# A change to a kernel

A Trainium2 kernel in raw Bass. Each change is traced through the code before it is run; then its result is given, and at the end why.

## The inputs

From the reference program:

~~~python
kernel_name = 'mk_flamingo_gated_d2_seqx_r4_698d0b'
~~~

The reference program's inputs, by name, type and shape:

~~~text
x: float32 [32, 112, 256]
ctx_768: float32 [32, 375, 192]
g_xattn: float32 [2]
g_ffn: float32 [2]
L0_xattn_Wq: float32 [256, 256]
L0_xattn_Wk: float32 [256, 192]
L0_xattn_Wv: float32 [256, 192]
L0_xattn_Wo: float32 [256, 256]
L0_xattn_bo: float32 [256]
L0_ffn_W: float32 [256, 256]
L0_ffn_b: float32 [256]
L0_ffn_lora_down: float32 [4, 100]
L0_ffn_lora_up: float32 [50, 4]
L0_ffn_down_aux: float32 [100, 256]
L0_ffn_up_aux: float32 [256, 50]
L1_xattn_Wq: float32 [256, 256]
L1_xattn_bq: float32 [256]
L1_xattn_Wk: float32 [192, 256]
L1_xattn_bk: float32 [256]
L1_xattn_Wv: float32 [192, 256]
L1_xattn_bv: float32 [256]
L1_ffn_W_qkv: float32 [256, 768]
L1_ffn_b_qkv: float32 [768]
L1_ffn_W_gate: float32 [256, 8]
L1_ffn_b_gate: float32 [8]
L1_ffn_W_experts: float32 [8, 256, 256]
L1_ffn_b_experts: float32 [8, 256]
~~~

## The kernel

This version passes the check below. Parts that the changes do not touch are left out, as marked.

~~~python
# ... lines 1 to 3 stand in the diff
F32 = mybir.dt.float32
F16 = mybir.dt.float16
U32 = mybir.dt.uint32
ALU = mybir.AluOpType
ACT = mybir.ActivationFunctionType
AX = mybir.AxisListType
P = 128
# ... lines 11 to 16 stand in the diff
class Chain:
    def __init__(self, sem, steps, by=1):
        self.sem, self.steps, self.by = sem, steps.split(), by
    def after(self, step, b):
# ... lines 21 to 27 stand in the diff
    LK = LKP * NKC
    KD = D // P
    H0, HD0 = 4, D // 4
# ... lines 31 to 37 stand in the diff
        def pair(name, shape):
            return sb(name + "_hi", shape, F16), sb(name + "_lo", shape, F16)
        def chain(name, steps, by=1):
            return Chain(ctx.enter_context(nc.semaphore(name)), steps, by)
        def sem(name):
            return ctx.enter_context(nc.semaphore(name))
        quad = ctx.enter_context(nc.psum_tensor("quad", [P, 4, 512], F32))
        bankD, bankC, bankB, bankE = (ctx.enter_context(nc.psum_tensor(f"bank{n}", [P, 512], F32)) for n in "DCBE")
        cst = sb("cst", list(consts.shape))
        ident = cst[:, 0:P]
        keep_hi_row = cst[0:2, P:P + 1]
        parity = cst[:, P + 1:P + 3]
        iota = cst[0:LQ, P + 3:P + 3 + E]
        minus_half = cst[0:LQ, P + 3 + E:P + 4 + E]
        c16 = sb("c16", list(consts16.shape), F16)
# ... lines 53 to 59 stand in the diff
        brow = sb("brow", [LQ, 3, D])
        gbrow = sb("gbrow", [LQ, 3, D])
        WQ, WK, WV, WO, WF = range(5)
        lin = sb("lin", [P, 5, KD, D])
        lin_hi, lin_lo = pair("linw", [P, 5, KD, D])
        wv1 = sb("wv1", [P, KD, D + 1])
# ... lines 66 to 70 left out
        l1q, l1k = sb("l1q", [P, KD, D]), sb("l1k", [P, KD, DN])
# ... lines 72 to 79 left out
        stack_h = sb("stack_h", [2, NST], F16)
        stack = sb("stack", [P, NST], F16)
        b_A = stack[:, 0:DN]
        b_qk = stack[:, DN:DN + NQK]
# ... lines 84 to 94 stand in the diff
        xin, xg = sb("xin", [LQ, D]), sb("xg", [LQ, D])
        x1, x1g = sb("x1", [LQ, D]), sb("x1g", [LQ, D])
# ... lines 97 to 109 left out
        qp_hi, qp_lo = pair("qp", [P, KD, LQ])
        mx1, m1h = sb("mx1", [LQ, 1]), sb("m1h", [P, LQ], F16)
        p1T = sb("p1T", [LKP, NKC, LQ])
        z = sb("z", [P, KD, LQ])
# ... lines 114 to 126 stand in the diff
                                  "experts_loaded")]
# ... lines 128 to 134 stand in the diff
        vps = chain("vps", "ps copy")
        ln = [chain(f"ln{n}", "stats mean_var var_eps rstd xn") for n in range(4)]
        xTs = [chain(f"xT{n}s", "ps hi lo") for n in range(4)]
        xg_s, x1g_s, x2g_s, acc_s = (chain(n, "sum") for n in ("xg_s", "x1g_s", "x2g_s", "acc_s"))
        qs = chain("qs", "ps hi lo")
        sh0 = [chain(f"sh0_{g}", "ps max") for g in range(2)]
        mt0 = chain("mt0", "ps copy")
        st0 = [chain(f"st0_{g}", "ps exp") for g in range(2)]
        pv0 = chain("pv0", "ps recip norm")
        ot_s = chain("ot_s", "ps hi lo")
        wo_s = chain("wo_s", "ps x1")
        f0_s = chain("f0_s", "ps x2")
        qps = chain("qps", "ps hi lo")
        sh1 = chain("sh1", "ps max")
        mt1 = chain("mt1", "ps copy")
        st1 = chain("st1", "ps exp")
        zs = chain("zs", "ps copy")
# ... lines 152 to 165 stand in the diff
        def at(i):
            return [i - s if 0 <= i - s < NB else None for s in range(4)]
# ... lines 168 to 175 left out
        def _(sp):
            sp.dma_start(cst[:], consts).then_inc(loads[0], DMA)
# ... lines 178 to 183 stand in the diff
                    sp.wait_ge(ctT[1].sem, ctT[1].after("lo", b - 1))
                sp.dma_start(ctf[:], ctx_T[b]).then_inc(ct_in.sem, DMA)
            def load_ctx_n(c):
                if past(c - 1):
                    sp.wait_ge(zs.sem, zs.after("ps", c - 1))
                sp.dma_start(ctn[:], ctx_n[c]).then_inc(cn_in.sem, DMA)
            def load_x(b):
                if past(b - 1):
                    sp.wait_ge(xg_s.sem, xg_s.after("sum", b - 1))
                    sp.wait_ge(ln[0].sem, ln[0].after("xn", b - 1))
                sp.dma_start(xin[:], x[b]).then_inc(x_in.sem, DMA)
            def copy_B_to_C(b):
                sp.wait_ge(copyAB.sem, copyAB.after("c", b))
# ... lines 197 to 209 stand in the diff
                sp.dma_start(out[d], xout[:]).then_inc(stored.sem, DMA)
            load_ctx_T(0)
            sp.dma_start(lin[:], w_lin).then_inc(loads[1], DMA)
            for t, w in ((ldT, lora_downT), (dax, down_aux), (luT, lora_upT), (uaT, up_auxT)):
                sp.dma_start(t[:], w).then_inc(loads[2], DMA)
            for t, w in ((l1q, w_l1qT), (l1k, w_l1kT), (l1b, b_l1q), (wv1, w_l1v)):
                sp.dma_start(t[:], w).then_inc(loads[3], DMA)
            for t, w in ((wqk, w_qk), (wvg, w_vg), (bex, b_exp)):
# ... lines 218 to 223 stand in the diff
                if C: load_ctx_n(c)
                if A and more: load_ctx_T(a + 1)
# ... lines 226 to 234 left out
            if past(NB - 1):
                sp.wait_ge(stored.sem, stored.after("c", NB - 1))
        @block.tensor
        def _(pe):
            mm = pe.matmul
            def group(o, terms):
                for n, (w, m) in enumerate(terms):
                    last = mm(o, w, m, start=(n == 0), stop=(n == len(terms) - 1))
                return last
            def three(wh, wl, mh, ml):
                return [(wh, mh), (wh, ml), (wl, mh)]
            pe.wait_ge(loads[2], 4 * DMA)
            mm(quad[0:RANK, 0, 0:D], ldT[:], dax[:], start=True, stop=True).then_inc(prep_pe, 1)
            pe.wait_ge(prep, 1)
            mm(quad[0:UDIM, 1, 0:D], luT[:], t1[:], start=True, stop=True).then_inc(prep_pe, 1)
            pe.wait_ge(prep, 2)
            for c in range(KD):
                last = mm(quad[:, 2, c * D:(c + 1) * D], t2[:, c * P:(c + 1) * P], uaT[:], start=True, stop=True)
            last.then_inc(prep_pe, 1)
            pe.wait_ge(loads[3], 4 * DMA)
            for m in range(KD):
                group((quad[:, 3, 0:DN], bankD[:, 0:DN])[m], [(l1q[:, c, m * P:(m + 1) * P], l1k[:, c, :]) for c in range(KD)])
# ... lines 257 to 263 stand in the diff
                terms = [(wh[:, 0], xh), (wh[:, 0], xl), (wl[:, 0], xh), (wh[:, 1], xs), (wl[:, 1], xs)]
                return terms if stationary_w else [(m, w) for w, m in terms]
            def project_k(a):
                pe.wait_ge(ctT[0].sem, ctT[0].after("lo", a))
                pe.wait_ge(ctT[1].sem, ctT[1].after("lo", a))
                if past(a - 1):
                    pe.wait_ge(st0[0].sem, st0[0].after("exp", a - 1))
                for m in range(KD):
                    last = group(quad[:, m, 0:LK], kv_terms(WK, slice(m * P, (m + 1) * P), slice(0, LK), True))
                last.then_inc(kps.sem, 1)
            def project_v(a):
                if past(a - 1):
                    pe.wait_ge(st0[1].sem, st0[1].after("exp", a - 1))
                for c in range(NKC):
                    last = group(quad[0:LKP, 2 + c // 2, c % 2 * D:(c % 2 + 1) * D],
                                 kv_terms(WV, slice(0, D), slice(c * LKP, (c + 1) * LKP), False))
                last.then_inc(vps.sem, 1)
            def norm_T(n, b, bank, free, step, fb):
# ... lines 282 to 284 left out
                for c in range(KD):
                    last = pe.transpose(bank[:, c * LQ:(c + 1) * LQ], xn[n][:, c * P:(c + 1) * P], ident[0:LQ, 0:LQ])
                last.then_inc(xTs[n].sem, 1)
            def project_q(b):
                pe.wait_ge(xTs[0].sem, xTs[0].after("lo", b))
                h, l = xT[0]
                for m in range(KD):
                    cols = slice(m * P, (m + 1) * P)
                    last = group(bankB[:, m * LQ:(m + 1) * LQ], [t for c in range(KD) for t in three(
                        lin_hi[:, WQ, c, cols], lin_lo[:, WQ, c, cols], h[:, c, :], l[:, c, :])])
                last.then_inc(qs.sem, 1)
            def scores0(b):
                pe.wait_ge(qs.sem, qs.after("hi", b))
                pe.wait_ge(kps.sem, kps.after("lo", b))
                pe.wait_ge(vps.sem, vps.after("copy", b))
                if past(b - 3):
                    pe.wait_ge(cb_s.sem, cb_s.after("sum", b - 3))
                for h in range(H0):
                    r, c = slice(h % 2 * HD0, h % 2 * HD0 + HD0), h // 2
                    last = mm(quad[0:LQ, h, 0:LK], q_hi[r, c, :], k_hi[r, c, :], start=True, stop=True)
# ... lines 305 to 309 left out
                pe.wait_ge(qs.sem, qs.after("lo", b))
                pe.transpose(bankB[:, 0:LQ], mx0[:], ident[0:LQ, 0:LQ]).then_inc(mt0.sem, 1)
            def scores0_T(g, b):
                pe.wait_ge(mt0.sem, mt0.after("copy", b))
                for c in ((0, 1), (2,))[g]:
                    keys = slice(c * LKP, (c + 1) * LKP)
                    for j in range(2):
                        for n in range(4):
                            for r in range(2):
# ... lines 319 to 322 left out
                                last = mm(quad[0:LKP, 2 * g + r, o:o + LQ], w, m, start=(n == 0), stop=(n == 3))
                last.then_inc(st0[g].sem, 1)
            def values0(b):
                pe.wait_ge(st0[0].sem, st0[0].after("exp", b))
                pe.wait_ge(st0[1].sem, st0[1].after("exp", b))
                for h in range(H0):
                    last = group(bankB[0:LQ, h * (HD0 + 1):(h + 1) * (HD0 + 1)],
                                 [(p0T[:, h % 2, c, h // 2, :], v0[:, c, h, :]) for c in range(NKC)])
                last.then_inc(pv0.sem, 1)
            def out0_T(b):
                pe.wait_ge(pv0.sem, pv0.after("norm", b))
                for c in range(KD):
                    last = pe.transpose(bankB[:, c * LQ:(c + 1) * LQ], o0[:, c * P:(c + 1) * P], ident[0:LQ, 0:LQ])
                last.then_inc(ot_s.sem, 1)
            def project_o(b):
                pe.wait_ge(ot_s.sem, ot_s.after("lo", b))
                group(bankB[0:LQ, 0:D], [t for c in range(KD) for t in three(
                    oT_hi[:, c, :], oT_lo[:, c, :], lin_hi[:, WO, c, :], lin_lo[:, WO, c, :])]).then_inc(wo_s.sem, 1)
            def ffn0(c_):
                pe.wait_ge(xTs[1].sem, xTs[1].after("lo", c_))
# ... lines 343 to 345 left out
            def query_keys(c_):
                pe.wait_ge(xTs[2].sem, xTs[2].after("lo", c_))
                h, l = xT[2]
                for m in range(KD):
                    cols = slice(m * P, (m + 1) * P)
                    last = group(bankC[:, m * LQ:(m + 1) * LQ], [t for c in range(KD) for t in three(
                        A_hi[:, c, cols], A_lo[:, c, cols], h[:, c, :], l[:, c, :])] + [(b_A[:, cols], ones16)])
# ... lines 353 to 373 stand in the diff
                pe.wait_ge(cn_in.sem, cn_in.after("c", c_))
                for m in range(KD):
                    last = group(bankC[:, m * LQ:(m + 1) * LQ],
                                 [(ctn[:, c, m * P:(m + 1) * P], p1T[:, c, :]) for c in range(NKC)])
# ... lines 378 to 385 stand in the diff
                for m in range(4):
                    cols = slice(m * P, (m + 1) * P)
                    last = group(bankD[:, m * LQ:(m + 1) * LQ], [t for c in range(KD) for t in three(
                        wqk_hi[:, c, cols], wqk_lo[:, c, cols], h[:, c, :], l[:, c, :])] + [(b_qk[:, cols], ones16)])
                last.then_inc(qk_s.sem, 1)
            def project_vg(d):
                pe.wait_ge(xTs[3].sem, xTs[3].after("lo", d))
# ... lines 393 to 395 left out
                group(bankE[0:LQ, 0:NVG], [t for c in range(KD) for t in three(
                    h[:, c, :], l[:, c, :], wvg_hi[:, c, :], wvg_lo[:, c, :])] + [(ones16, b_vg)]).then_inc(vg_s.sem, 1)
            def scores2(d, a, b):
                pe.wait_ge(qk_s.sem, qk_s.after("khi", d))
                if a is not None:
                    pe.wait_ge(kps.sem, kps.after("lo", a))
                    pe.wait_ge(vps.sem, vps.after("copy", a))
                elif b is not None:
                    pe.wait_ge(st0[0].sem, st0[0].after("exp", b))
                    pe.wait_ge(st0[1].sem, st0[1].after("exp", b))
                else:
                    pe.wait_ge(cb_s.sem, cb_s.after("sum", d - 1))
                for i in range(4):
                    for n in range(4):
                        r = slice(32 * n, 32 * n + 32)
                        last = mm(quad[0:LQ, n, i * LQ:(i + 1) * LQ], q2_hi[r, i // 2, i % 2, :], k2_hi[r, i // 2, :],
                                  start=True, stop=True)
                last.then_inc(sh2.sem, 1)
            def max2_T(d):
                pe.wait_ge(sh2.sem, sh2.after("max_b", d))
                pe.wait_ge(qk_s.sem, qk_s.after("klo", d))
                pe.transpose(bankD[:, 0:LQ], mx2[:], ident[0:LQ, 0:LQ]).then_inc(mt2.sem, 1)
            def scores2_T(d):
                pe.wait_ge(mt2.sem, mt2.after("copy", d))
                for c in range(KD):
                    for t in range(3):
                        for n in range(4):
                            r = slice(32 * n, 32 * n + 32)
                            mm(quad[0:LQ, n, c * 2 * LQ:(c + 1) * 2 * LQ], (k2_hi, k2_hi, k2_lo)[t][r, c, :],
                               (q2_hi, q2_lo, q2_hi)[t][r, c].rearrange("p s q -> p (s q)"), start=(t == 0), stop=False)
                    for i in (2 * c, 2 * c + 1):
                        for n in range(4):
# ... lines 428 to 437 stand in the diff
                cols = slice(2 * j, 2 * j + 2)
                group(bankE[0:LQ, 0:2 * D], [t for c in range(KD) for t in three(
# ... lines 440 to 459 stand in the diff
                if C: norm_T(1, c, bankC, o1_s, "x3", c - 1)
                if DD: norm_T(3, d, bankD, cT_s, "copy", d - 1)
# ... lines 462 to 489 left out
                if DD: values2(d)
                if DD: expert_bias(d)
# ... lines 492 to 498 stand in the diff
                if past(fb):
                    act.wait_ge(free.sem, free.after(fstep, fb))
                act.activation(dst, src, ACT.Copy, scale=scale).then_inc(ch.sem, 1)
            def cols(bank, k, w, rows=P):
                return bank[0:rows, 0:k * w].rearrange("p (k w) -> p k w", k=k)
# ... lines 504 to 511 left out
            def exp0(g, b):
                act.wait_ge(st0[g].sem, st0[g].after("ps", b))
                if past(b - 1):
                    act.wait_ge(pv0.sem, pv0.after("ps", b - 1))
                cs = (slice(0, 2), slice(2, 3))[g]
                w = (4, 2)[g] * LQ
                act.activation(p0T[:, :, cs].rearrange("p r c j q -> p r (c j q)"), quad[0:LKP, 2 * g:2 * g + 2, 0:w],
# ... lines 519 to 524 stand in the diff
                act.wait_ge(st1.sem, st1.after("ps", c))
                if past(c - 1):
                    act.wait_ge(zs.sem, zs.after("ps", c - 1))
                act.activation(p1T[:], cols(bankC, NKC, LQ, LKP), ACT.Exp, scale=SX ** -2).then_inc(st1.sem, 1)
            def sums1_copy(c):
                hi(zs, "ps", c, z[:], cols(bankC, KD, LQ), 1.0, o1_s, "ps", c - 1)
# ... lines 531 to 537 stand in the diff
                act.activation(k2_hi[:], bankD[:, 2 * LQ:4 * LQ].rearrange("p (k w) -> p k w", k=KD), ACT.Copy,
                               scale=1 / SW).then_inc(qk_s.sem, 1)
            def v2_copy(d):
# ... lines 541 to 548 stand in the diff
                    act.wait_ge(gate_s.sem, gate_s.after("recip", d - 1))
# ... lines 550 to 562 stand in the diff
                for n in range(2):
                    e = 2 * j + n
# ... lines 565 to 570 left out
            def body(a, b, c, d):
                A, B, C, DD = (v is not None for v in (a, b, c, d))
# ... lines 573 to 575 left out
                if B: hi(qs, "ps", b, q_hi[:], cols(bankB, KD, LQ), 1 / SW, st0[1], "ps", b - 1)
                if DD: qk_hi(d)
                if DD: v2_copy(d)
# ... lines 579 to 584 stand in the diff
                if B: exp0(1, b)
                if C: max1_copy(c)
                if DD: weigh_experts(1, d)
# ... lines 588 to 599 left out
        def _(dve):
            ts, stt, tt = dve.tensor_scalar, dve.scalar_tensor_tensor, dve.tensor_tensor
            done = [0]
            def prepared(ins):
                ins.then_inc(prep, 1)
                done[0] += 1
                dve.wait_ge(prep, done[0])
# ... lines 607 to 613 left out
            dve.wait_ge(loads[1], DMA)
# ... lines 615 to 617 left out
            dve.wait_ge(prep_pe, 4)
            for m in range(KD):
# ... lines 620 to 632 stand in the diff
            for n, s in enumerate((1 / (SX * SW), 1 / (SX * SW), 1.0, 1 / (SX * SW), 1.0)):
                prepared(ts(gsc[:, n:n + 1], th[:, min(n, 3):min(n, 3) + 1], s, None, ALU.mult))
# ... lines 635 to 637 left out
            def cols(bank, k, w, rows=P):
                return bank[0:rows, 0:k * w].rearrange("p (k w) -> p k w", k=k)
            def lo(ch, b, dst, src, scale, dst_hi, free, fstep, fb):
                dve.wait_ge(ch.sem, ch.after("hi", b))
                if past(fb):
                    dve.wait_ge(free.sem, free.after(fstep, fb))
                stt(dst, src, scale, dst_hi, ALU.mult, ALU.subtract).then_inc(ch.sem, 1)
# ... lines 645 to 656 left out
                    dve.wait_ge(xTs[n].sem, xTs[n].after("ps", b - 1))
# ... lines 658 to 667 left out
                dve.wait_ge(sh0[g].sem, sh0[g].after("ps", b))
                if past(b - 1):
                    dve.wait_ge(mt0.sem, mt0.after("ps", b - 1))
# ... lines 671 to 674 left out
                dve.wait_ge(pv0.sem, pv0.after("ps", b))
# ... lines 676 to 678 left out
                    dve.wait_ge(ot_s.sem, ot_s.after("ps", b - 1))
# ... lines 680 to 683 left out
            def residual(ch, step, b, dst, bank, gate, base, base_s, frees):
                dve.wait_ge(ch.sem, ch.after("gated" if ch is o1_s else "ps", b))
# ... lines 686 to 689 left out
                stt(dst[:], bank[0:LQ, 0:D], gate, base[:], ALU.mult, ALU.add).then_inc(ch.sem, 1)
            def max1(c):
                dve.wait_ge(sh1.sem, sh1.after("ps", c))
                if past(c - 1):
                    dve.wait_ge(mt1.sem, mt1.after("ps", c - 1))
                dve.tensor_reduce(mx1[:], bankC[0:LQ, 0:LK], AX.X, ALU.max).then_inc(sh1.sem, 1)
            def recip1(c):
                dve.wait_ge(o1_s.sem, o1_s.after("ps", c))
                dve.reciprocal(rr1[:], bankC[0:LQ, D:D + 1]).then_inc(o1_s.sem, 1)
                dve.wait_ge(o1_s.sem, o1_s.after("recip", c))
                ts(gr1[:], rr1[:], gsc[:, 2:3], None, ALU.mult).then_inc(o1_s.sem, 1)
# ... lines 701 to 713 stand in the diff
                    dve.wait_ge(vg_s.sem, vg_s.after("negmax", d - 1))
                dve.tensor_reduce(mg[:], bankE[0:LQ, D:D + E], AX.X, ALU.max).then_inc(vg_s.sem, 1)
                dve.wait_ge(vg_s.sem, vg_s.after("max", d))
                if past(d - 1):
                    dve.wait_ge(vg_s.sem, vg_s.after("exp", d - 1))
                ts(ng[:], mg[:], -1 / (SX * SW), None, ALU.mult).then_inc(vg_s.sem, 1)
            def gate_max(d):
                dve.wait_ge(vg_s.sem, vg_s.after("exp", d))
                if past(d - 1):
                    dve.wait_ge(gate_s.sem, gate_s.after("pick1", d - 1))
                dve.nop(nofuse=True)
                dve.max(top[:], eg[:]).then_inc(gate_s.sem, 1)
            def gate_index(d):
                dve.wait_ge(gate_s.sem, gate_s.after("top", d))
                dve.nop(nofuse=True)
                dve.max_index(topi[:], top[:], eg[:]).then_inc(gate_s.sem, 1)
            def gate_indexf(d):
                dve.wait_ge(gate_s.sem, gate_s.after("index", d))
                dve.tensor_copy(topf[:], topi[:, 0:2]).then_inc(gate_s.sem, 1)
            def gate_pick(d):
                dve.wait_ge(gate_s.sem, gate_s.after("indexf", d))
                if past(d - 1):
                    dve.wait_ge(gate_s.sem, gate_s.after("comb", d - 1))
                ts(pick0[:], iota, topf[:, 0:1], top[:, 0:1], ALU.is_equal, ALU.mult).then_inc(gate_s.sem, 1)
                ts(pick1[:], iota, topf[:, 1:2], top[:, 1:2], ALU.is_equal, ALU.mult).then_inc(gate_s.sem, 1)
            def gate_combine(d):
                dve.wait_ge(gate_s.sem, gate_s.after("pick1", d))
                if past(d - 1):
                    dve.wait_ge(gate_s.sem, gate_s.after("scaled", d - 1))
                tt(comb[:], pick0[:], pick1[:], ALU.add).then_inc(gate_s.sem, 1)
                dve.reciprocal(rsg[:], sg[:]).then_inc(gate_s.sem, 1)
            def gate_weights(d):
# ... lines 746 to 757 stand in the diff
                    dve.wait_ge(mt2.sem, mt2.after("ps", d - 1))
                for g in range(2):
                    dve.tensor_reduce(mx2[:].rearrange("p (n w) -> p n w", n=4)[:, 2 * g:2 * g + 2, 0:4],
                                      quad[0:LQ, 2 * g:2 * g + 2, 0:4 * LQ].rearrange("p n (i k) -> p n i k", i=4),
                                      AX.X, ALU.max).then_inc(sh2.sem, 1)
            def norm2(d):
                pv = quad[0:LQ, 0, 0:H1 * (HD1 + 1)].rearrange("p (h e) -> p h e", h=H1)
                dve.wait_ge(pv2.sem, pv2.after("ps", d))
                dve.reciprocal(rec2[:].rearrange("p (h o) -> p h o", o=1), pv[:, :, HD1:HD1 + 1]).then_inc(pv2.sem, 1)
                dve.wait_ge(pv2.sem, pv2.after("recip", d))
                if past(d - 1):
                    dve.wait_ge(fin.sem, fin.after("sum", d - 1))
                tt(o2[:].rearrange("p (h e) -> p h e", h=H1), pv[:, :, 0:HD1],
                   rec2[:].rearrange("p (h o) -> p h o", o=1).broadcast_to([LQ, H1, HD1]), ALU.mult)\
                    .then_inc(pv2.sem, 1)
            def combine_copy(d):
# ... lines 774 to 780 stand in the diff
                stt(o2[:], o2[:], gsc[:, 3 + 1:3 + 2], quad[0:LQ, 1, 0:D], ALU.mult, ALU.add).then_inc(cb_s.sem, 1)
            def xT_lo(n, b, bank, free, fstep):
                lo(xTs[n], b, xT[n][1][:], cols(bank, KD, LQ), SX, xT[n][0][:], free, fstep, b - 1)
            def body(a, b, c, d):
                A, B, C, DD = (v is not None for v in (a, b, c, d))
# ... lines 786 to 790 left out
                if C: stats(2, x2, f0_s, "x2", c)
                if C: mean_var(2, c)
                if C: normalise(2, x2, c)
                if B: max0(0, b)
# ... lines 795 to 800 stand in the diff
                if DD: gate_max(d)
                if DD: gate_index(d)
# ... lines 803 to 820 left out
                if C: normalise(3, x3, c)
                if B: residual(wo_s, "x1", b, x1, bankB, gsc[:, 0:1], xg, xg_s, [(ln[1], "xn"), (x1g_s, "sum")])
                if B: stats(1, x1, wo_s, "x1", b)
# ... lines 824 to 829 stand in the diff
        @block.gpsimd
        def _(pool):
            pool.memset(stack[:], 0.0).then_inc(prep_pool, 1)
# ... lines 833 to 843 stand in the diff
                pool.nop(nofuse=True)
                pool.tensor_scalar(ln_ve[n][:], ln_mv[n][:, 1:2], EPS, None, ALU.add).then_inc(ln[n].sem, 1)
# ... lines 846 to 852 left out
            def ctxT_hi(n, a):
# ... lines 854 to 856 left out
                    pool.wait_ge(vps.sem, vps.after("ps", a - 1))
                pool.nop(nofuse=True)
                pool.tensor_scalar(kvA[:, 2 * n, :], ctf[:, n, :], SX, 0.0, ALU.mult, ALU.add).then_inc(ctT[n].sem, 1)
            def start_sum(d):
                pool.wait_ge(o1_s.sem, o1_s.after("x3", d))
# ... lines 862 to 879 left out
            def body(a, b, c, d):
                A, B, C, DD = (v is not None for v in (a, b, c, d))
# ... lines 882 to 891 left out
                if C: rstd(3, c)
                if B: rstd(1, b)
                if B: add_bias(x1g, x1, 1, x1g_s, b, wo_s, "x1", f0_s, "x2")
# ... lines 895 to 902 stand in the diff
           L1_xattn_Wk, L1_xattn_bk, L1_xattn_Wv, L1_xattn_bv, L1_ffn_W_qkv, L1_ffn_b_qkv, L1_ffn_W_gate,
           L1_ffn_b_gate, L1_ffn_W_experts, L1_ffn_b_experts):
    import numpy as np
# ... lines 906 to 908 left out
    B, LQ, D = x.shape
    LK, DK = ctx_768.shape[1:]
    T = 128
# ... lines 912 to 916 left out
    ctx_T = np.concatenate([ctx, ctx[:, :, T:DK]], axis=2).transpose(0, 2, 1).reshape(B, 2, T, LK).transpose(0, 2, 1, 3)
    ctx_n = np.zeros((B, LK, 2 * T), np.float32)
    ctx_n[:, :, :DK] = ctx
    ctx_n[:, :, DK] = 1.0
    ctx_n = ctx_n.reshape(B, 3, LK // 3, 2 * T).transpose(0, 2, 1, 3)
    E = L1_ffn_W_gate.shape[1]
    consts = np.zeros((T, T + 4 + E), np.float32)
    consts[:, :T] = np.eye(T)
    consts[1, T] = -1.0
# ... lines 926 to 928 left out
    consts[:, T + 3 + E] = -0.5
    LKP = LK // 3
    ones16 = np.zeros((T, LQ), np.float16)
# ... lines 932 to 955 stand in the diff
                                                 np.asarray(L1_xattn_bv)]), (LQ, 3, D))),
        "w_lin": f(np.stack([rows(a["wq"].T), dup(a["wk"].T), dup(a["wv"].T), rows(a["wo"].T), rows(a["wf"].T)], axis=1)),
        "lora_downT": f(np.asarray(L0_ffn_lora_down).T), "down_aux": f(L0_ffn_down_aux),
# ... lines 959 to 961 left out
        "w_l1kT": f(rows(l1kT)),
        "b_l1q": f(np.repeat(np.asarray(L1_xattn_bq).reshape(2, T).T[:, :, None], 2, axis=2)),
        "w_qk": f(rows(a["wqkv"][:, :2 * D])),
# ... lines 965 to 971 stand in the diff
            for n, v in arrays.items()}
    out = nc.dram_tensor("out_x", _OUT[0], F32, kind="ExternalOutput").ap()
    flamingo_kernel(nc, out=out, **args)
    r = run_bass_kernel_spmd(nc, [{"in_" + n: v for n, v in arrays.items()}], core_ids=[0])
    return r.results[0]["out_x"]
~~~

## The check

Each version is built for the chip and then run in the instruction-level simulator with its race detector on. The run must end, and the outputs must be finite and agree with the reference within bounds. A version can fail by a data race, a semaphore race, a deadlock, NaN or inf, wrong values, a read of memory that it has not written, or a refusal by the build. The simulator fills memory that was never written with NaN and refuses most reads of bytes that still belong to an earlier tile.

## Change 1, to the kernel above

~~~diff
--- before.py
+++ after.py
@@ -1,3 +1,4 @@
+import math
 from contextlib import ExitStack
 import concourse.bass as bass
 from concourse import mybir
@@ -11,6 +12,7 @@
 SX = 16.0
 SW = 256.0
 SM = 1024.0
+SHIFT2 = math.log(16) * 4 * SX ** 2
 EPS = 1e-5
 DMA = 16
 PEEL = 4
@@ -21,7 +23,7 @@
         return b * (self.by * len(self.steps)) + self.by * (self.steps.index(step) + 1)
 def past(b):
     return not (isinstance(b, int) and b < 0)
-def flamingo_kernel(nc, x, ctx_T, ctx_n, consts, consts16, gates, bias_rows, w_lin, lora_downT, down_aux, lora_upT, up_auxT,
+def flamingo_kernel(nc, x, ctx_T, ctx_n, consts, consts16, k_init, gates, bias_rows, w_lin, lora_downT, down_aux, lora_upT, up_auxT,
                     w_l1v, w_l1qT, w_l1kT, b_l1q, w_qk, w_vg, b_stack, w_exp, b_exp, out):
     NB, LQ, D = x.shape
     _, LKP, NKC, DN = ctx_n.shape
@@ -31,7 +33,6 @@
     H1, HD1 = 16, D // 16
     E = w_exp.shape[2]
     NG = 4
-    DA = 193
     with ExitStack() as ctx:
         def sb(name, shape, dt=F32):
             return ctx.enter_context(nc.sbuf_tensor(name, shape, dt))
@@ -53,7 +54,6 @@
         ones16 = c16[:, 0:LQ]
         sel2 = c16[:, LQ:5 * LQ].rearrange("p (i k) -> p i k", i=4)
         sel0 = c16[:, 5 * LQ:5 * LQ + 2 * LKP].rearrange("p (j k) -> p j k", j=2)
-        sel1 = c16[:, 5 * LQ + 2 * LKP:5 * LQ + 3 * LKP]
         gate_in = sb("gate_in", [LQ, 4])
         th = sb("th", [LQ, 4])
         gsc = sb("gsc", [LQ, 6])
@@ -84,11 +84,12 @@
         b_vg = stack[:, DN + NQK:NST]
         wex = sb("wex", [P, KD, E, D])
         wex_hi, wex_lo = pair("wexs", [P, KD, E, D])
-        bex = sb("bex", [E, D])
+        bex = sb("bex", [P, D])
+        bex16 = sb("bex16", [P, D], F16)
         ctf = sb("ctf", [P, KD, LK])
         kvA, kvB = sb("kvA", [P, 3, LK], F16), sb("kvB", [P, 3, LK], F16)
         kc0 = sb("kc0", [P, 2, LK], F16)
-        kc1_hi, kc1_lo = pair("kc1", [P, LK])
+        kcA, kcB, kcm = (sb(n, [P, LK], F16) for n in ("kcA", "kcB", "kcm"))
         ctn = sb("ctn", [LKP, NKC, DN])
         k_hi, k_lo = pair("k", [P, KD, LK])
         v0 = sb("v0", [LKP, NKC, H0, HD0 + 1])
@@ -114,13 +115,14 @@
         rr1, gr1 = sb("rr1", [LQ, 1]), sb("gr1", [LQ, 1])
         q2_hi, q2_lo = pair("q2", [P, KD, 2, LQ])
         k2_hi, k2_lo = pair("k2", [P, KD, LQ])
-        v2 = sb("v2", [LQ, H1, HD1 + 1])
+        v2_hi, v2_lo = pair("v2", [LQ, H1, HD1 + 1])
         mg, ng, eg, sg = sb("mg", [LQ, 1]), sb("ng", [LQ, 1]), sb("eg", [LQ, E]), sb("sg", [LQ, 1])
         top, topi, topf = sb("top", [LQ, 8]), sb("topi", [LQ, 8], U32), sb("topf", [LQ, 2])
         pick0, pick1, comb = sb("pick0", [LQ, E]), sb("pick1", [LQ, E]), sb("comb", [LQ, E])
-        rsg, cgS, cgb, cT = sb("rsg", [LQ, 1]), sb("cgS", [LQ, E]), sb("cgb", [LQ, E]), sb("cT", [E, LQ])
+        rsg, cgS, cgb, cT = sb("rsg", [LQ, 1]), sb("cgS", [LQ, E]), sb("cgb", [LQ, P]), sb("cT", [P, LQ], F16)
         mx2, m2h = sb("mx2", [LQ, P]), sb("m2h", [P, LQ], F16)
         p2T = sb("p2T", [LQ, 4, 4, LQ])
+        p2_hi, p2_lo = pair("p2", [LQ, 4, 4, P])
         rec2, o2 = sb("rec2", [LQ, H1]), sb("o2", [LQ, D])
         part = sb("part", [LQ, E, D])
         loads = [sem(n) for n in ("consts_loaded", "linear_loaded", "lora_loaded", "layer1_loaded", "ffn1_loaded",
@@ -128,7 +130,7 @@
         prep, prep_pe, prep_act, prep_pool = sem("prep_dve"), sem("prep_pe"), sem("prep_act"), sem("prep_pool")
         ct_in, cn_in, x_in = chain("ct_in", "c", DMA), chain("cn_in", "c", DMA), chain("x_in", "x", DMA)
         copyAB = chain("copyAB", "c", DMA)
-        copyBC = chain("copyBC", "c0 hi lo", DMA)
+        copyBC = chain("copyBC", "c0 a_hi a_lo b m", DMA)
         stored = chain("stored", "c", DMA)
         ctT = [chain(f"ctT{n}", "hi lo") for n in range(2)]
         kps = chain("kps", "ps hi lo")
@@ -152,14 +154,15 @@
         o1_s = chain("o1_s", "ps recip gated x3")
         qk_s = chain("qk_s", "ps qhi khi qlo klo")
         vg_s = chain("vg_s", "ps v max negmax exp")
+        v2_s = chain("v2_s", "lo")
         gate_s = chain("gate_s", "top index indexf pick0 pick1 comb recip bias scaled")
         sh2 = chain("sh2", "ps max_a max_b")
         mt2 = chain("mt2", "ps copy")
-        st2 = chain("st2", "ps exp_a exp_b")
+        st2 = [chain(f"st2_{g}", ("ps hi exp lo", "hi exp lo")[g]) for g in range(2)]
         pv2 = chain("pv2", "ps recip norm")
         moe = [chain(f"moe{j}", "ps even odd") for j in range(NG)]
         moe_sum = [chain(f"moe_sum{j}", "even odd") for j in range(NG)]
-        cT_s = chain("cT_s", "ps copy")
+        cT_s = chain("cT_s", "ps hi copy")
         cb_s = chain("cb_s", "ps sum")
         fin = chain("fin", "sum")
         block = ctx.enter_context(nc.Block())
@@ -178,6 +181,8 @@
             sp.dma_start(c16[:], consts16).then_inc(loads[0], DMA)
             sp.dma_start(gate_in[:], gates).then_inc(loads[0], DMA)
             sp.dma_start(brow[:], bias_rows).then_inc(loads[0], DMA)
+            for n, t in enumerate((kcA, kcB, kcm)):
+                sp.dma_start(t[:], k_init[:, n, :]).then_inc(loads[0], DMA)
             def load_ctx_T(b):
                 if past(b - 1):
                     sp.wait_ge(ctT[0].sem, ctT[0].after("lo", b - 1))
@@ -197,13 +202,15 @@
                 if past(b - 1):
                     sp.wait_ge(st1.sem, st1.after("ps", b - 1))
                 sp.dma_start(kc0[:], kvB[:, 0:2, :]).then_inc(copyBC.sem, DMA)
-                sp.dma_start(kc1_hi[0:64, :], kvB[0:64, 2, :]).then_inc(copyBC.sem, DMA)
-                sp.dma_start(kc1_lo[0:64, :], kvB[64:P, 2, :]).then_inc(copyBC.sem, DMA)
+                sp.dma_start(kcA[0:64, :], kvB[0:64, 2, :]).then_inc(copyBC.sem, DMA)
+                sp.dma_start(kcA[64:P - 1, :], kvB[65:P, 2, :]).then_inc(copyBC.sem, DMA)
+                sp.dma_start(kcB[0:64, :], kvB[0:64, 2, :]).then_inc(copyBC.sem, DMA)
+                sp.dma_start(kcm[32:33, :], kvB[64:65, 2, :]).then_inc(copyBC.sem, DMA)
             def copy_A_to_B(a):
                 sp.wait_ge(ctT[0].sem, ctT[0].after("lo", a))
                 sp.wait_ge(ctT[1].sem, ctT[1].after("lo", a))
                 if past(a - 1):
-                    sp.wait_ge(copyBC.sem, copyBC.after("lo", a - 1))
+                    sp.wait_ge(copyBC.sem, copyBC.after("m", a - 1))
                 sp.dma_start(kvB[:], kvA[:]).then_inc(copyAB.sem, DMA)
             def store(d):
                 sp.wait_ge(fin.sem, fin.after("sum", d))
@@ -218,6 +225,7 @@
                 sp.dma_start(t[:], w).then_inc(loads[4], DMA)
             sp.dma_start(stack_f[:, DN:NST], b_stack).then_inc(loads[4], DMA)
             sp.dma_start(wex[:], w_exp).then_inc(loads[5], DMA)
+            sp.wait_ge(loads[0], 7 * DMA)
             def body(a, b, c, d, more):
                 A, B, C, DD = (v is not None for v in (a, b, c, d))
                 if A: load_x(a)
@@ -257,7 +265,7 @@
             group(bankC[0:2, 0:DN], [(l1b[:, c, :], l1k[:, c, :]) for c in range(KD)]).then_inc(prep_pe, 1)
             pe.wait_ge(prep, PREP)
             pe.wait_ge(prep_pool, POOL_PREP)
-            pe.wait_ge(loads[0], 4 * DMA)
+            pe.wait_ge(loads[0], 7 * DMA)
             def kv_terms(w, cols, keys, stationary_w):
                 wh, wl = lin_hi[:, w, :, cols], lin_lo[:, w, :, cols]
                 xh, xl, xs = kvA[:, 0, keys], kvA[:, 1, keys], kvA[:, 2, keys]
@@ -353,21 +361,18 @@
                 last.then_inc(qps.sem, 1)
             def scores1(c_):
                 pe.wait_ge(qps.sem, qps.after("lo", c_))
-                pe.wait_ge(copyBC.sem, copyBC.after("lo", c_))
-                R = slice(0, DA - P)
-                group(bankC[0:LQ, 0:LK], [(qp_hi[:, 0, :], kc0[:, 0, :]), (qp_hi[R, 1, :], kc1_hi[R, :])]).then_inc(sh1.sem, 1)
+                pe.wait_ge(copyBC.sem, copyBC.after("m", c_))
+                group(bankC[0:LQ, 0:LK], [(qp_hi[:, 0, :], kc0[:, 0, :]), (qp_hi[:, 1, :], kcA[:])]).then_inc(sh1.sem, 1)
             def max1_T(c_):
                 pe.wait_ge(sh1.sem, sh1.after("max", c_))
                 pe.transpose(bankC[0:1, 0:LQ], mx1[:], ident[0:LQ, 0:LQ]).then_inc(mt1.sem, 1)
             def scores1_T(c_):
                 pe.wait_ge(mt1.sem, mt1.after("copy", c_))
-                R, R64 = slice(0, DA - P), slice(0, 64)
                 for c in range(NKC):
                     keys = slice(c * LKP, (c + 1) * LKP)
                     last = group(bankC[0:LKP, c * LQ:(c + 1) * LQ], [
                         (kc0[:, 0, keys], qp_hi[:, 0, :]), (kc0[:, 0, keys], qp_lo[:, 0, :]), (kc0[:, 1, keys], qp_hi[:, 0, :]),
-                        (kc1_hi[R, keys], qp_hi[R, 1, :]), (kc1_hi[R, keys], qp_lo[R, 1, :]),
-                        (kc1_lo[R64, keys], qp_hi[R64, 1, :]), (sel1, m1h[:])])
+                        (kcA[:, keys], qp_hi[:, 1, :]), (kcB[:, keys], qp_lo[:, 1, :]), (kcm[:, keys], m1h[:])])
                 last.then_inc(st1.sem, 1)
             def sums1(c_):
                 pe.wait_ge(st1.sem, st1.after("exp", c_))
@@ -378,8 +383,7 @@
                 last.then_inc(zs.sem, 1)
             def out1(c_):
                 pe.wait_ge(zs.sem, zs.after("copy", c_))
-                R = slice(0, DA - P)
-                group(bankC[0:LQ, 0:D + 1], [(z[:, 0, :], wv1[:, 0, :]), (z[R, 1, :], wv1[R, 1, :])]).then_inc(o1_s.sem, 1)
+                group(bankC[0:LQ, 0:D + 1], [(z[:, c, :], wv1[:, c, :]) for c in range(KD)]).then_inc(o1_s.sem, 1)
             def project_qk(d):
                 pe.wait_ge(xTs[3].sem, xTs[3].after("lo", d))
                 h, l = xT[3]
@@ -428,10 +432,11 @@
                             r = slice(32 * n, 32 * n + 32)
                             last = mm(quad[0:LQ, n, i * LQ:(i + 1) * LQ], sel2[r, i, :], m2h[r, :], start=False,
                                       stop=(i % 2 == 1))
-                last.then_inc(st2.sem, 1)
+                last.then_inc(st2[0].sem, 1)
             def experts(j, d):
                 if j == 0:
                     pe.wait_ge(vg_s.sem, vg_s.after("exp", d))
+                    pe.wait_ge(v2_s.sem, v2_s.after("lo", d))
                 else:
                     pe.wait_ge(moe[j - 1].sem, moe[j - 1].after("odd", d))
                 h, l = xT[3]
@@ -440,20 +445,22 @@
                     h[:, c, :], l[:, c, :], wex_hi[:, c, cols].rearrange("p e n -> p (e n)"),
                     wex_lo[:, c, cols].rearrange("p e n -> p (e n)"))]).then_inc(moe[j].sem, 1)
             def values2(d):
-                pe.wait_ge(st2.sem, st2.after("exp_b", d))
+                pe.wait_ge(st2[0].sem, st2[0].after("lo", d))
+                pe.wait_ge(st2[1].sem, st2[1].after("lo", d))
+                pe.wait_ge(v2_s.sem, v2_s.after("lo", d))
                 for h in range(H1):
                     c, n, s = h // 8, h % 8 // 2, h % 2
-                    last = mm(quad[0:LQ, 0, h * (HD1 + 1):(h + 1) * (HD1 + 1)], p2T[:, n, 2 * c + s, :], v2[:, h, :],
-                              start=True, stop=True)
+                    last = group(quad[:, 0, h * (HD1 + 1):(h + 1) * (HD1 + 1)], three(
+                        p2_hi[:, n, 2 * c + s, :], p2_lo[:, n, 2 * c + s, :], v2_hi[:, h, :], v2_lo[:, h, :]))
                 last.then_inc(pv2.sem, 1)
             def combine_T(d):
                 pe.wait_ge(gate_s.sem, gate_s.after("bias", d))
                 pe.wait_ge(mt2.sem, mt2.after("copy", d))
-                pe.transpose(bankD[0:E, 0:LQ], cgb[:], ident[0:LQ, 0:LQ]).then_inc(cT_s.sem, 1)
+                pe.transpose(bankD[:, 0:LQ], cgb[:], ident[0:LQ, 0:LQ]).then_inc(cT_s.sem, 1)
             def expert_bias(d):
                 pe.wait_ge(cT_s.sem, cT_s.after("copy", d))
-                pe.wait_ge(st2.sem, st2.after("exp_b", d))
-                mm(quad[0:LQ, 1, 0:D], cT[:], bex[:], start=True, stop=True).then_inc(cb_s.sem, 1)
+                pe.wait_ge(st2[1].sem, st2[1].after("exp", d))
+                mm(quad[0:LQ, 1, 0:D], cT[:], bex16[:], start=True, stop=True).then_inc(cb_s.sem, 1)
             def body(a, b, c, d):
                 A, B, C, DD = (v is not None for v in (a, b, c, d))
                 if B: norm_T(0, b, bankB, wo_s, "x1", b - 1)
@@ -492,7 +499,7 @@
             iterations(pe, body)
         @block.scalar
         def _(act):
-            act.wait_ge(loads[0], 4 * DMA)
+            act.wait_ge(loads[0], 7 * DMA)
             act.activation(th[:], gate_in[:], ACT.Tanh).then_inc(prep_act, 1)
             def hi(ch, step, b, dst, src, scale, free, fstep, fb):
                 act.wait_ge(ch.sem, ch.after(step, b))
@@ -519,6 +526,11 @@
                                ACT.Exp, scale=HD0 ** -0.5 / SX ** 2).then_inc(st0[g].sem, 1)
             def out0_hi(b):
                 hi(ot_s, "ps", b, oT_hi[:], cols(bankB, KD, LQ), SX, wo_s, "ps", b - 1)
+            def qp_first(c):
+                act.wait_ge(qps.sem, qps.after("ps", c))
+                if past(c - 1):
+                    act.wait_ge(st1.sem, st1.after("ps", c - 1))
+                act.activation(m1h[32:33, :], bankC[0:1, LQ:2 * LQ], ACT.Copy, scale=1 / SW)
             def max1_copy(c):
                 hi(mt1, "ps", c, m1h[0:1, :], bankC[0:1, 0:LQ], 1 / SM, st1, "ps", c - 1)
             def exp1(c):
@@ -531,7 +543,7 @@
             def qk_hi(d):
                 act.wait_ge(qk_s.sem, qk_s.after("ps", d))
                 if past(d - 1):
-                    act.wait_ge(st2.sem, st2.after("ps", d - 1))
+                    act.wait_ge(st2[0].sem, st2[0].after("ps", d - 1))
                 for s in range(2):
                     last = act.activation(q2_hi[:, :, s, :], cols(bankD, KD, LQ), ACT.Identity, scale=parity[:, s:s + 1])
                 last.then_inc(qk_s.sem, 1)
@@ -541,8 +553,8 @@
                 act.wait_ge(vg_s.sem, vg_s.after("ps", d))
                 if past(d - 1):
                     act.wait_ge(pv2.sem, pv2.after("ps", d - 1))
-                act.activation(v2[:, :, 0:HD1], bankE[0:LQ, 0:D].rearrange("p (h e) -> p h e", h=H1), ACT.Copy,
-                               scale=1 / (SX * SW)).then_inc(vg_s.sem, 1)
+                act.activation(v2_hi[:, :, 0:HD1], bankE[0:LQ, 0:D].rearrange("p (h e) -> p h e", h=H1), ACT.Copy,
+                               scale=1 / SW).then_inc(vg_s.sem, 1)
             def gate_exp(d):
                 act.wait_ge(vg_s.sem, vg_s.after("negmax", d))
                 if past(d - 1):
@@ -550,13 +562,17 @@
                 act.activation(eg[:], bankE[0:LQ, D:D + E], ACT.Exp, bias=ng[:], scale=1 / (SX * SW), accum_out=sg[:])\
                     .then_inc(vg_s.sem, 1)
             def max2_copy(d):
-                hi(mt2, "ps", d, m2h[:], bankD[:, 0:LQ], 1 / SM, st2, "ps", d - 1)
+                hi(mt2, "ps", d, m2h[:], bankD[:, 0:LQ], 1 / SM, st2[0], "ps", d - 1)
             def exp2(g, d):
-                act.wait_ge(st2.sem, st2.after("ps", d))
+                act.wait_ge(st2[0].sem, st2[0].after("ps", d))
                 if past(d - 1):
                     act.wait_ge(pv2.sem, pv2.after("ps", d - 1))
+                ps = quad[0:LQ, 2 * g:2 * g + 2, 0:4 * LQ].rearrange("p n (i q) -> p n i q", i=4)
+                act.activation(p2_hi[:, 2 * g:2 * g + 2, :, 0:LQ], ps, ACT.Exp, scale=HD1 ** -0.5 / SX ** 2)\
+                    .then_inc(st2[g].sem, 1)
                 act.activation(p2T[:, 2 * g:2 * g + 2].rearrange("p n i q -> p n (i q)"),
-                               quad[0:LQ, 2 * g:2 * g + 2, 0:4 * LQ], ACT.Exp, scale=HD1 ** -0.5 / SX ** 2).then_inc(st2.sem, 1)
+                               quad[0:LQ, 2 * g:2 * g + 2, 0:4 * LQ], ACT.Exp, scale=HD1 ** -0.5 / SX ** 2)\
+                    .then_inc(st2[g].sem, 1)
             def weigh_experts(j, d):
                 act.wait_ge(moe[j].sem, moe[j].after("ps", d))
                 act.wait_ge(gate_s.sem, gate_s.after("scaled", d))
@@ -579,6 +595,7 @@
                 if C: xT_hi(2, c, bankC, qps, "ps")
                 if DD: gate_exp(d)
                 if B: max0_copy(b)
+                if C: qp_first(c)
                 if C: hi(qps, "ps", c, qp_hi[:], cols(bankC, KD, LQ), 1 / SW, st1, "ps", c - 1)
                 if DD: weigh_experts(0, d)
                 if B: exp0(0, b)
@@ -620,13 +637,15 @@
                 split_w(A_hi[:, m, :], A_lo[:, m, :], (quad[:, 3, 0:DN], bankD[:, 0:DN])[m])
             prepared(ts(stack_f[:, 0:DN], bankC[0:2, 0:DN], 1.0, None, ALU.mult))
             dve.wait_ge(loads[4], 4 * DMA)
-            dve.wait_ge(loads[0], 4 * DMA)
+            dve.wait_ge(loads[0], 7 * DMA)
             dve.wait_ge(prep_pool, POOL_PREP)
             prepared(ts(stack_f[:], stack_f[:], SW, None, ALU.mult))
             prepared(dve.tensor_copy(stack_h[:], stack_f[:]))
             prepared(stt(stack[0:2, :], stack_h[:], keep_hi_row, stack_f[:], ALU.mult, ALU.add))
             split_w(wqk_hi[:], wqk_lo[:], wqk[:])
             split_w(wvg_hi[:], wvg_lo[:], wvg[:])
+            prepared(dve.tensor_copy(bex16[:], bex[:]))
+            prepared(stt(bex16[64:64 + E, :], bex[64:64 + E, :], 1.0, bex16[64:64 + E, :], ALU.mult, ALU.subtract))
             dve.wait_ge(loads[5], DMA)
             split_w(wex_hi[:], wex_lo[:], wex[:])
             dve.wait_ge(prep_act, 1)
@@ -701,13 +720,26 @@
             def qk_lo(d):
                 dve.wait_ge(qk_s.sem, qk_s.after("khi", d))
                 if past(d - 1):
-                    dve.wait_ge(st2.sem, st2.after("ps", d - 1))
+                    dve.wait_ge(st2[0].sem, st2[0].after("ps", d - 1))
                 for s in range(2):
                     last = stt(q2_lo[:, :, s, :], cols(bankD, KD, LQ), parity[:, s:s + 1], q2_hi[:, :, s, :], ALU.mult,
                                ALU.subtract)
                 last.then_inc(qk_s.sem, 1)
                 stt(k2_lo[:], bankD[:, 2 * LQ:4 * LQ].rearrange("p (k w) -> p k w", k=KD), 1 / SW, k2_hi[:], ALU.mult,
                     ALU.subtract).then_inc(qk_s.sem, 1)
+            def v2_lower(d):
+                dve.wait_ge(vg_s.sem, vg_s.after("v", d))
+                if past(d - 1):
+                    dve.wait_ge(pv2.sem, pv2.after("ps", d - 1))
+                stt(v2_lo[:, :, 0:HD1], bankE[0:LQ, 0:D].rearrange("p (h e) -> p h e", h=H1), 1 / SW, v2_hi[:, :, 0:HD1],
+                    ALU.mult, ALU.subtract).then_inc(v2_s.sem, 1)
+            def probs2_lo(g, d):
+                dve.wait_ge(st2[g].sem, st2[g].after("exp", d))
+                if past(d - 1):
+                    dve.wait_ge(pv2.sem, pv2.after("ps", d - 1))
+                tt(p2_lo[:, 2 * g:2 * g + 2, :, 0:LQ].rearrange("p n i q -> p (n i) q"),
+                   p2T[:, 2 * g:2 * g + 2].rearrange("p n i q -> p (n i) q"),
+                   p2_hi[:, 2 * g:2 * g + 2, :, 0:LQ].rearrange("p n i q -> p (n i) q"), ALU.subtract).then_inc(st2[g].sem, 1)
             def gate_negmax(d):
                 dve.wait_ge(vg_s.sem, vg_s.after("v", d))
                 if past(d - 1):
@@ -746,12 +778,13 @@
                 dve.wait_ge(gate_s.sem, gate_s.after("recip", d))
                 if past(d - 1):
                     dve.wait_ge(cT_s.sem, cT_s.after("ps", d - 1))
-                ts(cgb[:], comb[:], rsg[:], gsc[:, 4:5], ALU.mult, ALU.mult).then_inc(gate_s.sem, 1)
+                ts(cgb[:].rearrange("p (t w) -> p t w", w=32)[:, 0:3, 0:E],
+                   comb[:].rearrange("p (t e) -> p t e", t=1).broadcast_to([LQ, 3, E]), rsg[:], gsc[:, 4:5], ALU.mult, ALU.mult).then_inc(gate_s.sem, 1)
             def gate_scaled(d):
                 dve.wait_ge(gate_s.sem, gate_s.after("bias", d))
                 if past(d - 1):
                     dve.wait_ge(moe[NG - 1].sem, moe[NG - 1].after("odd", d - 1))
-                ts(cgS[:], cgb[:], 1 / (SX * SW), None, ALU.mult).then_inc(gate_s.sem, 1)
+                ts(cgS[:], cgb[:, 0:E], 1 / (SX * SW), None, ALU.mult).then_inc(gate_s.sem, 1)
             def max2(d):
                 dve.wait_ge(sh2.sem, sh2.after("ps", d))
                 if past(d - 1):
@@ -774,7 +807,9 @@
                 dve.wait_ge(cT_s.sem, cT_s.after("ps", d))
                 if past(d - 1):
                     dve.wait_ge(cb_s.sem, cb_s.after("ps", d - 1))
-                dve.tensor_copy(cT[:], bankD[0:E, 0:LQ]).then_inc(cT_s.sem, 1)
+                dve.tensor_copy(cT[:], bankD[:, 0:LQ]).then_inc(cT_s.sem, 1)
+                dve.wait_ge(cT_s.sem, cT_s.after("hi", d))
+                stt(cT[32:32 + E, :], bankD[32:32 + E, 0:LQ], 1.0, cT[32:32 + E, :], ALU.mult, ALU.subtract).then_inc(cT_s.sem, 1)
             def add_bias2(d):
                 dve.wait_ge(cb_s.sem, cb_s.after("ps", d))
                 dve.wait_ge(pv2.sem, pv2.after("norm", d))
@@ -795,6 +830,7 @@
                 if B: max0(1, b)
                 if DD: qk_lo(d)
                 if DD: gate_negmax(d)
+                if DD: v2_lower(d)
                 if A: ctxT_lo(0, a)
                 if A: ctxT_lo(1, a)
                 if C: xT_lo(2, c, bankC, qps, "ps")
@@ -824,6 +860,8 @@
                 if B: mean_var(1, b)
                 if B: normalise(1, x1, b)
                 if DD: combine_copy(d)
+                if DD: probs2_lo(0, d)
+                if DD: probs2_lo(1, d)
                 if DD: norm2(d)
                 if DD: add_bias2(d)
             iterations(dve, body)
@@ -833,11 +871,14 @@
             pool.memset(mx0[:], 0.0).then_inc(prep_pool, 1)
             pool.memset(mx2[:], 0.0).then_inc(prep_pool, 1)
             pool.memset(m1h[:], 0.0).then_inc(prep_pool, 1)
+            pool.memset(cgb[:], 0.0).then_inc(prep_pool, 1)
             pool.memset(v0[:, :, :, HD0:HD0 + 1], 1.0).then_inc(prep_pool, 1)
-            pool.wait_ge(prep_pool, 5)
-            pool.memset(kc1_hi[64:P, :], SX).then_inc(prep_pool, 1)
-            pool.wait_ge(prep_pool, 6)
-            pool.memset(v2[:, :, HD1:HD1 + 1], 1.0).then_inc(prep_pool, 1)
+            pool.memset(v2_hi[:, :, HD1:HD1 + 1], SX).then_inc(prep_pool, 1)
+            pool.memset(v2_lo[:, :, HD1:HD1 + 1], 0.0).then_inc(prep_pool, 1)
+            pool.memset(p2_hi[:], 0.0).then_inc(prep_pool, 1)
+            pool.memset(p2_lo[:], 0.0).then_inc(prep_pool, 1)
+            pool.wait_ge(prep_pool, 3)
+            pool.memset(mx2[:].rearrange("p (n w) -> p n w", n=4)[:, :, 4:5], -SHIFT2).then_inc(prep_pool, 1)
             pool.wait_ge(prep, PREP)
             def rstd(n, b):
                 pool.wait_ge(ln[n].sem, ln[n].after("mean_var", b))
@@ -895,8 +936,8 @@
                 if DD: add_experts(3, d)
                 if DD: finish(d)
             iterations(pool, body)
-PREP = 27
-POOL_PREP = 7
+PREP = 29
+POOL_PREP = 11
 _OUT = ((32, 112, 256), "float32")
 def kernel(x, ctx_768, g_xattn, g_ffn, L0_xattn_Wq, L0_xattn_Wk, L0_xattn_Wv, L0_xattn_Wo, L0_xattn_bo, L0_ffn_W,
            L0_ffn_b, L0_ffn_lora_down, L0_ffn_lora_up, L0_ffn_down_aux, L0_ffn_up_aux, L1_xattn_Wq, L1_xattn_bq,
@@ -932,24 +973,30 @@
     ones16[0:2] = 16.0
     sel2 = np.zeros((T, 4, LQ), np.float16)
     sel0 = np.zeros((T, 2, LKP), np.float16)
-    sel1 = np.zeros((T, LKP), np.float16)
     for i in range(4):
         sel2[i::32, i] = -1024.0
+    sel2[4::32] = -1024.0
     for j in range(2):
         sel0[j::64, j] = -1024.0
-    sel1[0] = -1024.0
-    consts16 = np.concatenate([ones16, sel2.reshape(T, -1), sel0.reshape(T, -1), sel1], axis=1)
+    consts16 = np.concatenate([ones16, sel2.reshape(T, -1), sel0.reshape(T, -1)], axis=1)
+    k_init = np.zeros((T, 3, LK), np.float16)
+    k_init[T - 1, 0:2] = 16.0
+    k_init[0, 2] = -1024.0
     a = {k: np.asarray(v) for k, v in dict(
         wq=L0_xattn_Wq, wk=L0_xattn_Wk, wv=L0_xattn_Wv, wo=L0_xattn_Wo, wf=L0_ffn_W, l1v=L1_xattn_Wv, l1q=L1_xattn_Wq,
         l1k=L1_xattn_Wk, wqkv=L1_ffn_W_qkv, bqkv=L1_ffn_b_qkv, wg=L1_ffn_W_gate, bg=L1_ffn_b_gate).items()}
     l1kT = np.zeros((D, 2 * T), np.float32)
     l1kT[:, :DK] = a["l1k"].T
-    l1kT[:, DK] = np.asarray(L1_xattn_bk)
+    l1kT[:, DK:2 * T - 1] = a["l1k"].T[:, T + 1:]
+    l1kT[:, 2 * T - 1] = np.asarray(L1_xattn_bk)
     l1v = np.zeros((2 * T, D + 1), np.float32)
     l1v[:DK, :D] = a["l1v"]
     l1v[DK, D] = 1.0
+    b_exp = np.zeros((T, D), np.float32)
+    for j in range(0, 96, 32):
+        b_exp[j:j + E] = np.asarray(L1_ffn_b_experts)
     arrays = {
-        "x": f(x), "ctx_T": f(ctx_T), "ctx_n": f(ctx_n), "consts": consts, "consts16": f(consts16),
+        "x": f(x), "ctx_T": f(ctx_T), "ctx_n": f(ctx_n), "consts": consts, "consts16": f(consts16), "k_init": f(k_init),
         "gates": f(np.broadcast_to(np.stack([np.asarray(g_xattn)[0], np.asarray(g_ffn)[0], np.asarray(g_xattn)[1],
                                              np.asarray(g_ffn)[1]]), (LQ, 4))),
         "bias_rows": f(np.broadcast_to(np.stack([np.asarray(L0_xattn_bo), np.asarray(L0_ffn_b),
@@ -965,7 +1012,7 @@
         "w_vg": f(rows(np.concatenate([a["wqkv"][:, 2 * D:], a["wg"]], axis=1))),
         "b_stack": f(np.broadcast_to(np.concatenate([a["bqkv"], a["bg"]]), (2, 3 * D + E))),
         "w_exp": f(np.asarray(L1_ffn_W_experts).reshape(E, 2, T, D).transpose(2, 1, 0, 3)),
-        "b_exp": f(L1_ffn_b_experts),
+        "b_exp": f(b_exp),
     }
     nc = bacc.Bacc("TRN2", target_bir_lowering=False, num_devices=1)
     args = {n: nc.dram_tensor("in_" + n, v.shape, mybir.dt.from_np(v.dtype), kind="ExternalInput").ap()
~~~

### Trace

1. Hunks in order.
- `SHIFT2`, argument `k_init` added; `DA`, `sel1` removed.
- `bex` becomes [P, D]; new `bex16`, `kcA/kcB/kcm`, `v2_hi/lo`, `p2_hi/lo`; `cgb` [LQ, P]; `cT` [P, LQ] F16.
- Chains: `copyBC` five steps, new `v2_s`, `st2` split in two, `cT_s` gains "hi".
- SP: three more DMAs on `loads[0]`, five copies on `copyBC`, wait `7 * DMA`.
- PE: `scores1`, `scores1_T`, `out1` use full 128 rows; `experts` waits `v2_s`; `values2` writes `quad[:, 0, ...]` in three terms; `combine_T` writes 128 partitions of bankD; `expert_bias` in F16.
- ACT: new `qp_first` writing `m1h[32:33]`; `v2_copy` to `v2_hi`; `exp2` has two activations.
- DVE: two more `prepared`; `v2_lower`, `probs2_lo`; `cgb` in three blocks; `combine_copy` in two steps.
- POOL: new memsets; `PREP` 29, `POOL_PREP` 11.
- Host: `sel2` row 4, `k_init`, `l1kT`, `b_exp` layouts.

2. Counts. Shapes: NB=32, LQ=112, D=256, DK=192, H1=16, HD1=16. `loads[0]`: cst, c16, gate_in, brow plus three gives 7, all waits are 112. `PREP`: 27+2=29. Pool memsets: stack, mx0, mx2, m1h, cgb, v0, v2_hi, v2_lo, p2_hi, p2_lo, mx2 column 4: 11. All three agree with the constants.

3. `pool.wait_ge(prep_pool, 3)` before rewriting `mx2` column 4. Does 3 prove the third memset finished? One engine increments this semaphore. The Trainium skill, "GPSIMD Engine Reference", states that each Q7 core works through instructions in order and an instruction completes when all eight cores are done, so a count of 3 covers the `mx2` memset. The old code waited for the full count issued so far; here ten are issued, so a strict semaphore check on this partial wait is a small open risk.

4. `copyBC`: five DMAs, 80 per trip. Printed waits use "m": 80 for b=0, 160 for b=1, 2560 for b=31. Can trip b+1 increments fill trip b's count? `copy_B_to_C(b+1)` waits `st1.after("ps", b)`, which follows `scores1(b)` and its wait for 80(b+1); it also waits `copyAB` "c" of b+1, issued after `copyBC.after("m", b)`. No overlap of trips. The first writes into `kcA/kcB/kcm` follow `sp.wait_ge(loads[0], 7 * DMA)`, so `k_init` lands first. Destinations `kcA[0:64]` and `kcA[64:127]` are disjoint; source 65:128 is 63 rows, matching.

5. Layer-1 arithmetic. Columns of `l1kT`: 0..191 the key weights, 192..254 features 129..191 (63 columns, shapes agree), 255 the bias. Chunk 1 of qp: rows 0..63 features 128..191, rows 64..126 features 129..191, row 127 bias. `kcA`: hi rows, lo of features 129..191, row 127 = 16. `kcB`: hi rows, zeros, row 127 = 16. The missing lo of feature 128 comes through `kcm` row 32 times `m1h` row 32, which is `bankC[0:1, 112:224]` scaled by 1/SW, equal to `qp_hi[0, 1, :]`. `kcm` row 0 = -1024 replaces `sel1`. The terms sum as before. `out1` reads `z[:, 1, :]` fully: `sums1_copy` writes all of `z`, and rows past 192 of `l1v` are zero.

6. `qp_first(c)` carries no `then_inc`. Who reads `m1h[32:33]`? `scores1_T` after `mt1.after("copy", c)`, incremented by the later ACT instruction `max1_copy`. Who overwrites its PSUM source? `scores1(c)` after `qps` "lo", which follows ACT's `hi` increment, the next ACT instruction. The Trainium skill, "PSUM — Partial Sum Buffer", gives the ScalarE queue as strict FIFO; that start order plus the later increment is the only cover. DVE's `lo` read of bankC waits for "hi", so no two engines share the bank. The write after last trip's read waits `st1` "ps" c-1. Covered, on in-order completion of ACT.

7. bankE readers. `v2_copy` (ACT) reads `bankE[0:112, 0:256]` and increments `vg_s` "v". Then DVE `gate_negmax` reads `bankE[0:112, 256:256+E]`, and its `ts(ng...)` increments "negmax". Two instructions follow that increment:
- ACT `gate_exp(d)`: waits `vg_s.after("negmax", d)`, reads `bankE[0:LQ, D:D + E]`.
- DVE `v2_lower(d)`: next in the DVE body, waits `vg_s.after("v", d)` and `pv2` "ps" d-1, reads `bankE[0:LQ, 0:D]`.

8. Is either ordered after the other? For d=0: `vg_s` reaches 4 at negmax. `gate_exp(0)` needs 4; its second wait is skipped. `v2_lower(0)` needs 2, already met. `gate_exp` does not wait on `v2_s`; only PE does. `v2_lower` does not wait for value 5 ("exp"). Indirect path: ACT runs `xT_hi(2, c)` before `gate_exp`, waiting `xTs[2]` "ps", which depends on DVE `normalise(2, x2, c)`, issued before `v2_lower`. The DVE instruction that waits on ACT's `xT_hi`, `xT_lo(2, c)`, comes after `v2_lower`. No chain links them; the same holds for d=15 and d=31. Both touch bankE on partitions 0..111, quadrants 0 to 3. The PSUM page cited in step 6 says a ScalarE read against a VectorE read on one bank and quadrant collides even at disjoint columns. In the old code these bankE reads were serial: v copy, max, exp. This is a new unordered pair, both released by the same event.

9. bankE overwrite: `experts(0, d)` waits "exp" and `v2_s` "lo", so the PE write follows both readers.

10. `st2`: chain 0 has 4 per trip (ps, hi, exp, lo: 1..4, then 5..8), chain 1 has 3. Each step is gated by the one before, and `scores2_T(d+1)` follows `values2(d)` on PE. `exp2(1, d)` waits `st2[0]` "ps", possibly already passed to 2 or 3, in a fixed causal order. `values2` writes quad bank 0 after both "lo"; `expert_bias` writes bank 1 after `st2[1]` "exp", later on ACT than `exp2(0)` by group number (those body lines are left out). Columns 112..127 of `p2_hi/lo` are zeroed, so output partitions 112..127 get zeros.

11. Shift: `mx2` column 4 = -SHIFT2, copied at 1/1024 and multiplied by -1024 gives +ln16·1024; exp scale 0.25/256 yields factor 16. Probabilities reach 16, finite in F16. The ones column of `v2_hi` is SX, matching v scaled by SX; the ratio cancels both.

12. Expert bias: `cT` rows 0.. hi, 32.. lo, 64.. hi; `bex16` rows 0.. hi, 32.. hi, 64.. lo. Correct three-term product. `stt` on `cT[32:32 + E]` and on `bex16[64:64 + E]` have matching start partitions; one PSUM input only. `cgb` unused columns are zeroed. Both matmul operands are F16.

13. Space: about 8 KiB for `p2_hi/lo` plus small tiles; the total cannot be formed from the printed lines.

14. Weighing. Counts, layouts and operands close. The fault found is the unordered ACT read (`gate_exp`) and DVE read (`v2_lower`) of bankE, present on every trip from d=0. Lesser risks: the increment-free `qp_first` write (also a race kind), the partial pool wait, SBUF space. The forecast is a PSUM bank conflict reported as a data race.

Verdict before the run: it fails with a data race (chance of passing: 22 in 100).

### Result

The version failed with a data race.

~~~text
PsumBankConflict: PSUM bank conflict (core 0): Activation READ(bankE) and the earlier DVE READ(bankE) both use PSUM bank 7, partitions 0-31, and nothing orders them: the earlier instruction is DVE instruction #99 and engine Activation is only synchronized with DVE instructions through #98.
Prior Instruction I-3071 : DVE TensorScalarPtr wait:S[vg_s]>=2 out=[dt.float16@v2_lo_set:[[272, 112], [17, 16], [1, 16]]] in=[dt.float32@bankE_set:[[512, 112], [1, 256]], 0.00390625, dt.float16@v2_hi_set:[[272, 112], [17, 16], [1, 16]]] op0=AluOpType.mult reverse0=False op1=AluOpType.subtract reverse1=False apply_transpose=False is_tensor_scalar_addr=False is_scalar_tensor_tensor=True is_tensor_tensor_scan=False negate_second_output=False  update:S[v2_s]++1
Current Instruction I-2376 : ACT Activation wait:S[vg_s]>=4 out=[dt.float32@eg_set:[[8, 112], [1, 8]], dt.float32@sg_set:[[1, 112], [1, 1]]] in=[dt.float32@bankE_set+256:[[512, 112], [1, 8]], dt.float32@ng_set:[[1, 112], [1, 1]], 0.000244140625, 0] func=ActivationFunctionType.Exp  update:S[vg_s]++1
~~~

## Trying a fix

Steps 7 and 8 found this. DVE #99 is `v2_lower`, I-3071, released at `vg_s` >= 2; I-2376 is `gate_exp`, released at >= 4. Both read bank 7, and Activation knows DVE only through #98. `gate_exp` must additionally wait for `v2_s`, which depends on nothing it produces.

~~~diff
--- before.py
+++ after.py
@@ -558,4 +558,5 @@
             def gate_exp(d):
                 act.wait_ge(vg_s.sem, vg_s.after("negmax", d))
+                act.wait_ge(v2_s.sem, v2_s.after("lo", d))
                 if past(d - 1):
                     act.wait_ge(gate_s.sem, gate_s.after("recip", d - 1))
~~~

The wait places the ACT read after the DVE read on every trip. `v2_lower` needs only "v" and the previous trip's `pv2` "ps", both ahead of `gate_exp`, so no cycle forms; no count or space changes. `experts` already follows both readers. What remains is a fault that the first stop hid: the increment-free `qp_first`, the split softmax values, or left-out lines. Steps 4, 10 and 12 hold on recounting, which favours a pass. Chance of passing: 85 in 100.

The patched version passed the check.

The run confirms the added wait and accepts the increment-free `qp_first` and the partial pool wait; the patched version was not run on a chip. The patch cures the fault, giving up only the overlap of the two bankE reads. In the forecast, "needs only" holds for semaphore waits: `v2_lower` also stands behind `gate_negmax` in the DVE's order. No other printed place shows the slip, and `experts`' own `v2_s` wait is now implied by "exp".

## Why change 1 failed

The rule comes from the Trainium skill, "PSUM — Partial Sum Buffer": two engines that access one bank and quadrant at the same time collide, read against read and at disjoint columns included. Before the change `gate_exp` was protected because the printed DVE read of bankE, the max, came before "negmax".

On a chip the fault would show when the two reads overlap in time: that page reports status 1004 and mostly wrong data for colliding readers. Neither version was run on a chip.

The trace in hindsight. The forecast of the trace was right, and by the right cause; steps 7 and 8 decided it. The last words of step 8, "both released by the same event", are inexact: "negmax" releases `gate_exp`, while `v2_lower` has its wait met by "v" and is held back only by its place in the DVE's order. The patched version passed with the other risks unchanged. The checker thus accepts step 6's `qp_first` without an increment, covered by the later ACT increment. It also accepts step 3's `pool.wait_ge(prep_pool, 3)`: the increments that this wait does not count are ordered after the three that it counts, which makes them safe. The failing version was built and run, which settles the space question of step 13. Step 10 rested on left-out ACT body lines for the order of `exp2`, as it said; step 8's indirect path used the left-out waits of `xT_hi` and `norm_T`.

To carry over. When a change adds an access to a PSUM bank, read or write, list every other engine's access to that bank and quadrant, those at other columns included, and check that a wait chain orders each pair. An instruction issued after the increment that releases the other engine is not covered by it.
